# A change to a kernel

A Trainium2 kernel in raw Bass. Each change is traced through the code before it is run; then its result is given, and at the end why.

## The inputs

From the reference program:

~~~python
kernel_name = 'mk_xattn_seq_d1_seqx_r2_59d396'
~~~

The reference program's inputs, by name, type and shape:

~~~text
x: float32 [16, 100, 640]
ctx_768: float32 [16, 722, 384]
L0_xattn_Wq: float32 [640, 640]
L0_xattn_Wk: float32 [384, 640]
L0_xattn_Wv: float32 [384, 640]
L0_xattn_Wq_ca: float32 [4, 640]
L0_xattn_Wk_ca: float32 [384, 640]
L0_xattn_Wv_ca: float32 [384, 640]
L0_xattn_Wout: float32 [640, 640]
L0_xattn_b_out: float32 [640]
~~~

## The kernel

This version passes the check below. Parts that the changes do not touch are left out, as marked.

~~~python
from contextlib import ExitStack
import concourse.bass as bass
from concourse import mybir
F32 = mybir.dt.float32
F32R = mybir.dt.float32r
ALU = mybir.AluOpType
ACT = mybir.ActivationFunctionType
AX = mybir.AxisListType
B, S, H = 16, 100, 640
HEADS = 8
D = H // HEADS
C = 384
T = 4
KEYS = 722 - T
# ... lines 15 to 20 stand in the diff
KT = 6
KP = (KEYS + KT - 1) // KT
KPAD = KT * KP
HALF = KPAD // 2
MT = (R + 127) // 128
RH = R // 2
GT = 4 * S
# ... lines 28 to 31 left out
def raw(ap):
    return ap.bitcast(F32)
def wait_apart(eng, sem, value, passed):
    eng.wait_ge(sem, value)
    eng.sem_inc(passed, 1)
def products(a, b):
    return ((a[0], b[0]), (a[0], b[1]), (a[1], b[0]))
def build(nc, x, xT, encT, encN, caT, asel, Wq, WqT, WkT, Wv, WqcaBD, Wkca, Wvca, Wout, bout, out):
    q_d = nc.dram_tensor("q_split", [2, H, NT], F32R).ap()
    g_d = nc.dram_tensor("g_split", [2, HT, NT], F32R).ap()
    wk_d = nc.dram_tensor("wk_split", [2, H, C], F32R).ap()
# ... lines 43 to 53 stand in the diff
        project_queries(nc, xT, Wq, WqcaBD, q_d, g_d)
        attend(nc, Wv_s, ident, headmask, wbig, x, encT, encN, asel, q_d, g_d, wk_d, wo_d, v2_d, m_d, hs_d)
        project_out(nc, wbig, x, bout, hs_d, out)
def prepare_weights(nc, wbig, Wv_s, ident, headmask, caT, WqT, WkT, Wv, Wkca, Wvca, Wout,
                    wk_d, wo_d, v2_d, m_d):
    with ExitStack() as ctx:
        def sb(name, shape, dt=F32):
            return ctx.enter_context(nc.sbuf_tensor(name, shape, dt))
        def sem(name):
            return ctx.enter_context(nc.semaphore(name))
# ... lines 64 to 89 left out
        v2 = [sb(f"v2_{p}", [B * T, H], F32R) for p in "hl"]
        M = [sb(f"M_{p}", [D, B, HEADS, HT], F32R) for p in "hl"]
        psum = [ctx.enter_context(nc.psum_tensor(f"psw{j}", [128, 512], F32)) for j in range(4)]
        s_raw = [sem(f"s_raw{j}") for j in range(RING)]
        s_hi, s_lo = sem("s_hi"), sem("s_lo")
        s_const = sem("s_const")
# ... lines 96 to 98 left out
        s_st = sem("s_st")
# ... lines 100 to 103 left out
        with nc.Block() as block:
            @block.sync
            def _(sp):
# ... lines 107 to 122 left out
                for p in range(2):
                    sp.dma_start(raw(m_d[p].rearrange("b d n -> d b n")),
                                 raw(M[p][:, :, :, :].rearrange("d b a n -> d b (a n)"))).then_inc(s_st, 16)
                sp.wait_ge(s_st, 16 * STORES)
            @block.gpsimd
            def _(pool):
                nc.gpsimd.memset(ident[:, :], 0.0).then_inc(s_const, 1)
                nc.gpsimd.memset(headmask[:, :], 1.0).then_inc(s_const, 1)
# ... lines 131 to 141 stand in the diff
                return psum[h1 % 4][0:D, :].rearrange("d (h b t) -> d h b t", h=HEADS, b=B)
            @block.scalar
            def _(act):
                def high(k):
                    n = order[k]
                    act.wait_ge(s_raw[k % RING], 16 * (k // RING + 1))
                    nc.scalar.activation(split[n][0], rawview(n), ACT.Copy).then_inc(s_hi, 1)
# ... lines 149 to 165 left out
                def low(k):
                    n = order[k]
                    dve.wait_ge(s_hi, k + 1)
                    nc.vector.tensor_tensor(split[n][1], rawview(n), split[n][0], ALU.subtract).then_inc(s_lo, 1)
# ... lines 170 to 216 left out
def project_queries(nc, xT, Wq, WqcaBD, q_d, g_d):
    with ExitStack() as ctx:
        def sb(name, shape, dt=F32):
            return ctx.enter_context(nc.sbuf_tensor(name, shape, dt))
        def sem(name):
            return ctx.enter_context(nc.semaphore(name))
# ... lines 223 to 231 left out
        ps = [ctx.enter_context(nc.psum_tensor(f"psq{j}", [128, 512], F32)) for j in range(NP)]
        s_w, s_whi, s_wlo, s_xr = sem("s_w"), sem("s_whi"), sem("s_wlo"), sem("s_xr")
        s_xhi, s_xlo, s_q, s_qhi, s_qlo, s_qst = (sem(n) for n in ("s_xhi", "s_xlo", "s_q", "s_qhi", "s_qlo", "s_qst"))
        s_pass = sem("s_pass")
        STORES = 4
        x_view = xT.rearrange("(c p) n -> p c n", p=128)
        with nc.Block() as block:
# ... lines 239 to 243 left out
                def store(g):
                    wait_apart(sp, s_qlo, NP * g + NP, s_pass)
                    for p in range(2):
                        sp.dma_start(raw(q_d[p].rearrange("(c p) n -> p c n", p=128)[:, :, bass.ds(g * GT, GT)]),
                                     raw(qs[p][:, :, :])).then_inc(s_qst, 16)
                        sp.dma_start(raw(g_d[p][:, bass.ds(g * GT, GT)]), raw(gs[p][:, :])).then_inc(s_qst, 16)
# ... lines 250 to 293 left out
            def _(pe):
                pe.wait_ge(s_wlo, 2)
                def group(g, first):
                    for j in range(NP):
# ... lines 298 to 300 left out
                        M = 128 if j < FT else HT
# ... lines 302 to 312 left out
def attend(nc, Wv_s, ident, headmask, wbig, x, encT, encN, asel, q_d, g_d, wk_d, wo_d, v2_d, m_d, hs_d):
    with ExitStack() as ctx:
        def sb(name, shape, dt=F32):
            return ctx.enter_context(nc.sbuf_tensor(name, shape, dt))
        def pair(name, shape):
            return [sb(f"{name}_{p}", shape, F32R) for p in "hl"]
        def sem(name):
            return ctx.enter_context(nc.semaphore(name))
        PRING = 3
# ... lines 322 to 324 left out
        eT, eN = pair("encT", [128, CT, KEYS]), pair("encN", [KP, KT, C])
        qk = pair("qk", [128, CT, R])
        P = [sb(f"probs{j}", [128, KPAD]) for j in range(PRING)]
# ... lines 328 to 345 stand in the diff
        wk = wbig[0:STK, :, 0:HEADS * C].rearrange("p a (h c) -> p a h c", h=HEADS)
        psS = [ctx.enter_context(nc.psum_tensor(f"psS{j}", [128, 2, 512], F32)) for j in range(2)]
        psT = ctx.enter_context(nc.psum_tensor("psT", [128, 2, 512], F32))
# ... lines 349 to 356 stand in the diff
        def tile_in(m):
            return psS[m % 2][0:rows(m), :, 0:HALF]
        def tile_exp(m):
# ... lines 360 to 367 left out
        with nc.Block() as block:
            @block.sync
            def _(sp):
                def load_ahead(b, first=False):
                    def free(name, n):
                        if not first:
                            wait_apart(sp, s[name], n, s["passed_sp"])
                    free("qkp", 6 * b)
                    for p in range(2):
                        q3 = q_d[p].rearrange("(h d) n -> d h n", d=D)[:, :, bass.ds(b * S, S)]
                        sp.dma_start(raw(qst[p][0:D, :, :]), raw(q3)).then_inc(s["qin"], 16)
                        qh = q_d[0].rearrange("(h d) n -> d h n", d=D)[p * EX:(p + 1) * EX, :, bass.ds(b * S, S)]
                        sp.dma_start(raw(qst[p][D:STK, :, :]), raw(qh)).then_inc(s["qin"], 16)
# ... lines 381 to 389 stand in the diff
                    sp.dma_start(xr[:, :], x[bass.ds(b, 1)].rearrange("o p j -> (o p) j")).then_inc(s["xin"], 16)
                    free("b2c", b)
                    for p in range(2):
                        sp.dma_start(raw(Ms[p][:, :, :].rearrange("d a n -> d (a n)")),
                                     raw(m_d[p][bass.ds(b, 1)].rearrange("o d n -> (o d) n"))).then_inc(s["min"], 16)
                    wait_apart(sp, s["encT"], b + 1, s["passed_sp"])
# ... lines 396 to 411 stand in the diff
                    sp.dma_start(raw(wk[D:STK, p]),
                                 raw(wk_d[1].rearrange("(h d) c -> d h c", d=D)[p * EX:(p + 1) * EX]))\
                      .then_inc(s["wkin"], 16)
                load_ahead(0, first=True)
                load_v2(0)
                with sp.Fori(0, B - 1) as i:
                    load_ahead(i + 1)
                    store_hs(i, 0)
                    wait_apart(sp, s["hsp"], 2 * i + 2, s["passed_sp"])
                    load_v2(i + 1)
                    store_hs(i, 1)
                for p in range(2):
# ... lines 424 to 447 stand in the diff
                    pool.wait_ge(s["xhi"], b + 1)
                    nc.gpsimd.tensor_tensor(xs[1][:, :], xr[:, :], xs[0][:, :], ALU.subtract).then_inc(s["xlo"], 1)
                    pool.wait_ge(s["rawT"], 16 * b + 16)
                    if not first:
                        wait_apart(pool, s["scores"], MT * b, s["passed_pool"])
# ... lines 453 to 457 left out
                    if not first:
                        wait_apart(pool, s["u"], 2 * CT * b, s["passed_pool"])
                    nc.gpsimd.tensor_copy(eN[0][:, :, :], rawN[:, :, :]).then_inc(s["encNhi"], 1)
# ... lines 461 to 472 stand in the diff
            @block.tensor
            def _(pe):
                def scores(i, m):
                    n = rows(m)
                    if m == 0:
                        pe.wait_ge(s["qklo"], 6 * i + 6)
# ... lines 479 to 481 left out
                    for half in range(2):
                        k0 = half * (KEYS - HALF)
                        j = 0
                        for c in range(CT):
                            for a, e in products(qk, eT):
                                mm = pe.matmul(psS[m % 2][0:n, half, 0:HALF], a[:, c, m * 128:m * 128 + n],
                                               e[:, c, k0:k0 + HALF], start=(j == 0), stop=(j == 3 * CT - 1))
                                j += 1
                    mm.then_inc(s["scores"], 1)
# ... lines 491 to 497 stand in the diff
                        mm = pe.transpose(psT[0:KP, k // 3, (k % 3) * 128:(k % 3 + 1) * 128],
                                          P[m % PRING][:, k * KP:(k + 1) * KP], ident[:, :])
                    mm.then_inc(s["pt"], 1)
                def context(i, u):
                    half, c = divmod(u, CT)
# ... lines 503 to 508 stand in the diff
                    if u >= 2:
                        pe.wait_ge(s["ulo"], 2 * CT * i + u - 1)
# ... lines 511 to 517 stand in the diff
                def queries(b, j, first=False):
                    half, c = divmod(j, CT)
                    if j == 0:
# ... lines 521 to 527 left out
                    for h in range(4):
                        for p in range(2):
                            mm = pe.matmul(qk_bank(j)[:, h * S:(h + 1) * S],
                                           wk[:, p, 4 * half + h, c * 128:(c + 1) * 128],
                                           qst[p][:, 4 * half + h, :], start=(p == 0), stop=(p == 1))
                    mm.then_inc(s["qkp"], 1)
                def values(i, half):
# ... lines 535 to 541 stand in the diff
                        j = 0
                        for c in range(CT):
# ... lines 544 to 560 stand in the diff
                    for h in range(HEADS):
                        mm = pe.transpose(psB[0:S, h // 4, (h % 4) * S:(h % 4 + 1) * S], P1[:, h, :], ident[0:S, 0:S])
                    mm.then_inc(s["b2t"], 1)
                def b2_values(i):
                    pe.wait_ge(s["p1lo"], i + 1)
                    pe.wait_ge(s["xlo"], i + 1)
                    for h in range(HEADS):
                        for j, (w, a) in enumerate(products(xs, P1T)):
                            mm = pe.matmul(psB[0:D, h // 4, (h % 4) * S:(h % 4 + 1) * S],
                                           w[:, h * D:(h + 1) * D], a[:, h, :], start=(j == 0), stop=(j == 2))
                    mm.then_inc(s["b2pv"], 1)
                def b2_scores2(i):
                    pe.wait_ge(s["hs1lo"], i + 1)
                    pe.wait_ge(s["min"], 32 * i + 32)
                    for h in range(HEADS):
                        for j, (a, w) in enumerate(products([t[:, h // 4, (h % 4) * S:(h % 4 + 1) * S] for t in hs1T],
                                                            [t[:, h, :] for t in Ms])):
                            mm = pe.matmul(psB[0:S, 0, 0:HT], a, w, start=(h == 0 and j == 0),
                                           stop=(h == HEADS - 1 and j == 2))
# ... lines 580 to 586 stand in the diff
                    scores(i, 0)
                    b2_scores(i)
# ... lines 589 to 611 stand in the diff
                    context(i, 3)
# ... lines 613 to 620 stand in the diff
                    queries(0, j, first=True)
                with pe.Fori(0, B - 1) as i:
# ... lines 623 to 625 left out
            def _(act):
                def expo(i, m):
                    n = rows(m)
                    act.wait_ge(s["negmax"], MT * i + m + 1)
                    if m >= PRING:
                        act.wait_ge(s["pt"], MT * i + m - PRING + 1)
                    nc.scalar.activation(P[m % PRING][0:n, 0:KEYS].rearrange("p (a k) -> p a k", a=2), tile_exp(m),
                                         ACT.Exp, bias=negmax[0:n, m:m + 1],
                                         accum_out=total[0:n, m:m + 1]).then_inc(s["exp"], 1)
                def pt_high(i, m):
                    n = rows(m)
                    act.wait_ge(s["pt"], MT * i + m + 1)
                    nc.scalar.activation(
                        PT[0][:, :, m * 128:m * 128 + n].rearrange("p (a k) n -> p a k n", a=2),
                        psT[0:KP, :, 0:384].rearrange("p a (k n) -> p a k n", k=3)[:, :, :, 0:n],
                        ACT.Copy).then_inc(s["pthi"], 1)
                def u_high(i, u):
# ... lines 643 to 658 stand in the diff
                def b2_pt_high(i):
                    act.wait_ge(s["b2t"], i + 1)
                    nc.scalar.activation(P1T[0][:, :, :].rearrange("p (a h) j -> p a (h j)", a=2),
                                         psB[0:S, :, 0:RH], ACT.Copy).then_inc(s["p1hi"], 1)
                def b2_hs_high(i):
                    act.wait_ge(s["b2pv"], i + 1)
                    nc.scalar.activation(hs1T[0], psB[0:D, :, 0:RH], ACT.Copy).then_inc(s["hs1hi"], 1)
                def b2_exp2(i):
                    act.wait_ge(s["c2sub"], i + 1)
# ... lines 668 to 709 stand in the diff
                with act.Fori(0, B - 1) as i:
                    batch(i)
                batch(B - 1, last=True)
            @block.vector
            def _(dve):
                def rowmax(i, m):
                    n = rows(m)
                    dve.wait_ge(s["scores"], MT * i + m + 1)
                    nc.vector.tensor_reduce(negmax[0:n, m:m + 1], tile_in(m), AX.XY, ALU.max,
                                            negate=True).then_inc(s["negmax"], 1)
                def norm(i, m):
# ... lines 721 to 726 left out
                def pt_low(i, m):
                    n = rows(m)
                    dve.wait_ge(s["pthi"], MT * i + m + 1)
                    o = [PT[p][:, :, m * 128:m * 128 + n].rearrange("p (a k) n -> p a k n", a=2) for p in range(2)]
                    nc.vector.tensor_tensor(
                        o[1], psT[0:KP, :, 0:384].rearrange("p a (k n) -> p a k n", k=3)[:, :, :, 0:n], o[0],
# ... lines 733 to 739 stand in the diff
                    cols = slice(half * RH, (half + 1) * RH)
# ... lines 741 to 750 stand in the diff
                    nc.vector.tensor_reduce(st1[:, 0, :].rearrange("p (a h) -> p a h", a=2), v, AX.X, ALU.max,
                                            negate=True).then_inc(s["b2max"], 1)
                    dve.wait_ge(s["b2max"], i + 1)
# ... lines 754 to 757 left out
                def b2_norm(i):
                    dve.wait_ge(s["b2exp"], i + 1)
                    nc.vector.tensor_reduce(st1[:, 1, :], P1[:, :, :], AX.X, ALU.add).then_inc(s["b2sum"], 1)
# ... lines 761 to 767 left out
                def b2_pt_low(i):
                    dve.wait_ge(s["p1hi"], i + 1)
                    o = [P1T[p][:, :, :].rearrange("p (a h) j -> p a (h j)", a=2) for p in range(2)]
                    nc.vector.tensor_tensor(o[1], psB[0:S, :, 0:RH], o[0], ALU.subtract).then_inc(s["p1lo"], 1)
                def b2_hs_low(i):
                    dve.wait_ge(s["hs1hi"], i + 1)
                    nc.vector.tensor_tensor(hs1T[1], psB[0:D, :, 0:RH], hs1T[0], ALU.subtract).then_inc(s["hs1lo"], 1)
                def b2_less_max2(i):
                    dve.wait_ge(s["b2c"], i + 1)
                    v = psB[0:S, 0, 0:HT].rearrange("p (h t) -> p h t", h=HEADS)
                    nc.vector.tensor_reduce(st2[:, 0, :], v, AX.X, ALU.max, negate=True).then_inc(s["c2max"], 1)
                    dve.wait_ge(s["c2max"], i + 1)
                    nc.vector.tensor_tensor(
                        P2[:, :, :], v, st2[:, 0, :].rearrange("p (h o) -> p h o", o=1).to_broadcast([S, HEADS, T]),
                        ALU.add).then_inc(s["c2sub"], 1)
                def b2_norm2(i):
                    dve.wait_ge(s["b2exp2"], i + 1)
                    nc.vector.tensor_reduce(st2[:, 1, :], P2[:, :, :], AX.X, ALU.add).then_inc(s["c2sum"], 1)
                    dve.wait_ge(s["c2sum"], i + 1)
# ... lines 787 to 845 stand in the diff
                    batch(i)
                batch(B - 1, last=True)
def project_out(nc, wbig, x, bout, hs_d, out):
# ... lines 849 to 891 stand in the diff
                        k = 0
                        for c in range(FT):
                            for a, w in products(hsT[j], wo):
                                mm = pe.matmul(ps[j][0:n, half, 0:HW], a[:, c, 0:n], w[:, c, half * HW:(half + 1) * HW],
                                               start=(k == 0), stop=(k == 3 * FT - 1))
                                k += 1
                    mm.then_inc(s_mm, 1)
                tile(0, 0, first=True)
                tile(0, 1, first=True)
                with pe.Fori(1, FULL // 2) as r:
                    tile(r, 0)
                    tile(r, 1)
# ... lines 904 to 935 stand in the diff
    import concourse.bacc as _bacc
    from concourse import mybir as _mybir
    from concourse.bass_utils import run_bass_kernel_spmd as _run
    x = _np.asarray(x)
    ctx = _np.asarray(ctx_768)
    Wq, Wk = _np.asarray(L0_xattn_Wq), _np.asarray(L0_xattn_Wk)
    Wq_ca = _np.asarray(L0_xattn_Wq_ca)
    enc, ca = ctx[:, :KEYS], ctx[:, KEYS:]
    encN = _np.zeros((B, KPAD, C), x.dtype)
    encN[:, :KEYS] = enc
    picked = _np.linspace(0, C - 1, S).astype(_np.int64)
# ... lines 947 to 949 left out
    laid = {
        "x": x,
        "xT": x.reshape(NT, H).T,
# ... lines 953 to 959 stand in the diff
        "Wv": L0_xattn_Wv,
        "WqcaBD": wg,
# ... lines 962 to 976 left out
~~~

## The check

Each version is built for the chip and then run in the instruction-level simulator with its race detector on. The run must end, and the outputs must be finite and agree with the reference within bounds. A version can fail by a data race, a semaphore race, a deadlock, NaN or inf, wrong values, a read of memory that it has not written, or a refusal by the build. The simulator fills memory that was never written with NaN and refuses most reads of bytes that still belong to an earlier tile.

## Change 1, to the kernel above

~~~diff
--- before.py
+++ after.py
@@ -15,6 +15,7 @@
 NT = B * S
 R = HEADS * S
 HT = HEADS * T
+ST = 3 * HT
 SCALE = float(D) ** -0.5
 CT = C // 128
 FT = H // 128
@@ -43,11 +44,11 @@
     wo_d = nc.dram_tensor("wo_split", [2, 128, FT * H], F32R).ap()
     v2_d = nc.dram_tensor("v2_split", [2, B, T, H], F32R).ap()
     m_d = nc.dram_tensor("m_split", [2, B, D, HEADS * HT], F32R).ap()
-    hs_d = nc.dram_tensor("hs_split", [2, H, NT], F32R).ap()
+    hs_d = nc.dram_tensor("hs_all", [H, NT], F32).ap()
     with ExitStack() as keep:
         Wv_s = [keep.enter_context(nc.sbuf_tensor(f"Wv_{p}", [128, CT, H], F32R)) for p in "hl"]
         ident = keep.enter_context(nc.sbuf_tensor("ident", [128, 128], F32))
-        headmask = keep.enter_context(nc.sbuf_tensor("headmask", [HT, HEADS], F32))
+        headmask = keep.enter_context(nc.sbuf_tensor("headmask", [ST, HEADS], F32))
         wbig = keep.enter_context(nc.sbuf_tensor("wbig", [128, 2, FT * H], F32R))
         prepare_weights(nc, wbig, Wv_s, ident, headmask, caT, WqT, WkT, Wv, Wkca, Wvca, Wout,
                         wk_d, wo_d, v2_d, m_d)
@@ -131,11 +132,15 @@
                 pool.wait_ge(s_const, 2)
                 nc.gpsimd.affine_select(out=ident[:, :], in_=ident[:, :], compare_op=ALU.not_equal, fill=1.0,
                                         base=0, pattern=[[-1, 128]], channel_multiplier=1).then_inc(s_const, 1)
-                nc.gpsimd.affine_select(out=headmask[:, :], in_=headmask[:, :], compare_op=ALU.is_ge, fill=0.0,
-                                        base=0, pattern=[[-T, HEADS]], channel_multiplier=1).then_inc(s_const, 1)
-                pool.wait_ge(s_const, 4)
-                nc.gpsimd.affine_select(out=headmask[:, :], in_=headmask[:, :], compare_op=ALU.is_ge, fill=0.0,
-                                        base=T - 1, pattern=[[T, HEADS]], channel_multiplier=-1).then_inc(s_const, 1)
+                done = 3
+                for k in range(3):
+                    block = headmask[k * HT:(k + 1) * HT, :]
+                    for op in (dict(base=0, pattern=[[-T, HEADS]], channel_multiplier=1),
+                               dict(base=T - 1, pattern=[[T, HEADS]], channel_multiplier=-1)):
+                        pool.wait_ge(s_const, done)
+                        nc.gpsimd.affine_select(out=block, in_=block, compare_op=ALU.is_ge, fill=0.0,
+                                                **op).then_inc(s_const, 1)
+                        done += 1
             def m_view(p, h1):
                 return M[p][:, :, h1, :].rearrange("d b (h t) -> d h b t", h=HEADS)
             def ps_m(h1):
@@ -328,18 +333,19 @@
         PT = pair("PT", [KP, KT, R])
         UT = pair("UT", [128, CT, RH])
         qst = pair("qstack", [STK, HEADS, S])
-        hs = pair("hs", [D, 2, RH])
+        hs = sb("hs", [D, 2, RH])
         negmax, total, inv = sb("negmax", [128, MT]), sb("total", [128, MT]), sb("inv", [128, MT])
         xr, xs = sb("x_raw", [S, H]), pair("x", [S, H])
-        ar, As = sb("a_raw", [HT, S]), pair("a", [HT, S])
-        g = pair("g_in", [HT, S])
-        gbd = pair("gbd", [HT, HEADS, S])
-        v2 = pair("v2bd", [HT, H])
+        ar, As = sb("a_raw", [ST, S]), sb("a", [ST, S], F32R)
+        g = sb("g_in", [ST, S], F32R)
+        gbd = sb("gbd", [ST, HEADS, S], F32R)
+        v2 = sb("v2bd", [ST, H], F32R)
         Ms = pair("Min", [D, HEADS, HT])
         P1 = sb("P1", [S, HEADS, S])
         P1T = pair("P1T", [S, HEADS, S])
         P2 = sb("P2", [S, HEADS, T])
-        P2T = pair("P2T", [HT, S])
+        P2x3 = sb("P2x3", [S, 3, HEADS, T])
+        P2T = sb("P2T", [ST, S], F32R)
         st1 = sb("st1", [S, 3, HEADS])
         st2 = sb("st2", [S, 3, HEADS])
         hs1T = [UT[p][0:D, 0:2, :] for p in range(2)]
@@ -349,8 +355,8 @@
         psB = ctx.enter_context(nc.psum_tensor("psB", [128, 2, 512], F32))
         names = """rawT rawN qin gin ain xin v2in min wkin hsout woin
             scores pt u qkp hsp b2s b2t b2pv b2c b2t2
-            exp pthi uhi qkhi hshi b2exp p1hi hs1hi b2exp2 p2hi
-            negmax inv norm ptlo ulo qklo hslo b2max b2sub b2sum b2inv b2norm p1lo hs1lo
+            exp pthi uhi qkhi b2exp p1hi hs1hi b2exp2 p2hi
+            negmax inv norm ptlo ulo qklo hs b2max b2sub b2sum b2inv b2norm p1lo hs1lo
             c2max c2sub c2sum c2inv c2norm p2lo ready passed_sp passed_pool
             encThi encT encNhi encN gbd ahi a xhi xlo v2bd""".split()
         s = {n: sem("s_" + n) for n in names}
@@ -381,9 +387,10 @@
                     free("encN", b)
                     sp.dma_start(rawT[:, :, :], encT[bass.ds(b, 1)].rearrange("o (c p) k -> p (o c) k", p=128))\
                       .then_inc(s["rawT"], 16)
-                    free("gbd", 2 * b)
-                    for p in range(2):
-                        sp.dma_start(raw(g[p][:, :]), raw(g_d[p][:, bass.ds(b * S, S)])).then_inc(s["gin"], 16)
+                    free("gbd", b)
+                    for k, p in enumerate((0, 1, 0)):
+                        sp.dma_start(raw(g[k * HT:(k + 1) * HT, :]), raw(g_d[p][:, bass.ds(b * S, S)]))\
+                          .then_inc(s["gin"], 16)
                     free("a", b)
                     sp.dma_start(ar[:, :], asel[bass.ds(b, 1)].rearrange("o p j -> (o p) j")).then_inc(s["ain"], 16)
                     free("xlo", b)
@@ -396,16 +403,13 @@
                     sp.dma_start(rawN[:, :, :], encN[bass.ds(b, 1)].rearrange("o (k p) c -> p (o k) c", p=KP))\
                       .then_inc(s["rawN"], 16)
                 def load_v2(b):
-                    for p in range(2):
-                        src = v2_d[p][bass.ds(b, 1)].rearrange("o t n -> (o t) n")
-                        for h in range(HEADS):
-                            sp.dma_start(raw(v2[p][h * T:(h + 1) * T, :]), raw(src)).then_inc(s["v2in"], 16)
+                    for k, p in enumerate((0, 0, 1)):
+                        src = v2_d[p][bass.ds(b, 1)].to_broadcast([HEADS, T, H])
+                        sp.dma_start(raw(v2[k * HT:(k + 1) * HT, :]), raw(src)).then_inc(s["v2in"], 16)
                 def store_hs(b, half):
-                    wait_apart(sp, s["hslo"], 2 * b + half + 2, s["passed_sp"])
-                    for p in range(2):
-                        dst = hs_d[p].rearrange("(a h d) n -> a d h n", a=2, d=D)[half][:, :, bass.ds(b * S, S)]
-                        sp.dma_start(raw(dst), raw(hs[p][:, half, :].rearrange("d (h n) -> d h n", h=4)))\
-                          .then_inc(s["hsout"], 16)
+                    wait_apart(sp, s["hs"], 2 * b + half + 2, s["passed_sp"])
+                    dst = hs_d.rearrange("(a h d) n -> a d h n", a=2, d=D)[half][:, :, bass.ds(b * S, S)]
+                    sp.dma_start(dst, hs[:, half, :].rearrange("d (h n) -> d h n", h=4)).then_inc(s["hsout"], 16)
                 for p in range(2):
                     sp.dma_start(raw(wk[0:D, p]), raw(wk_d[0].rearrange("(h d) c -> d h c", d=D)))\
                       .then_inc(s["wkin"], 16)
@@ -424,24 +428,25 @@
                     sp.dma_start(raw(wbig[:, p, :]), raw(wo_d[p])).then_inc(s["woin"], 16)
                 store_hs(B - 1, 0)
                 store_hs(B - 1, 1)
-                sp.wait_ge(s["hsout"], 1 + 16 * 4 * B)
+                sp.wait_ge(s["hsout"], 1 + 16 * 2 * B)
                 sp.wait_ge(s["woin"], 32)
             @block.gpsimd
             def _(pool):
                 def split_inputs(b, first=False):
-                    pool.wait_ge(s["gin"], 32 * b + 32)
+                    pool.wait_ge(s["gin"], 48 * b + 48)
                     if not first:
                         pool.wait_ge(s["b2s"], b)
-                    for p in range(2):
-                        nc.gpsimd.tensor_tensor(
-                            gbd[p][:, :, :], g[p][:, :].rearrange("p (o j) -> p o j", o=1).to_broadcast([HT, HEADS, S]),
-                            headmask[:, :].rearrange("p (h o) -> p h o", o=1).to_broadcast([HT, HEADS, S]),
-                            ALU.mult).then_inc(s["gbd"], 1)
+                    nc.gpsimd.tensor_tensor(
+                        gbd[:, :, :], g[:, :].rearrange("p (o j) -> p o j", o=1).to_broadcast([ST, HEADS, S]),
+                        headmask[:, :].rearrange("p (h o) -> p h o", o=1).to_broadcast([ST, HEADS, S]),
+                        ALU.mult).then_inc(s["gbd"], 1)
                     wait_apart(pool, s["ain"], 16 * b + 16, s["passed_pool"])
-                    nc.gpsimd.tensor_copy(As[0][:, :], ar[:, :]).then_inc(s["ahi"], 1)
+                    nc.gpsimd.tensor_copy(As[:, :], ar[:, :]).then_inc(s["ahi"], 1)
                     pool.wait_ge(s["ahi"], b + 1)
-                    nc.gpsimd.tensor_tensor(As[1][:, :], ar[:, :], As[0][:, :], ALU.subtract).then_inc(s["a"], 1)
-                    pool.wait_ge(s["xin"], 16 * b + 16)
+                    low = slice(2 * HT, ST)
+                    nc.gpsimd.tensor_tensor(As[low, :], ar[low, :], As[low, :], ALU.subtract).then_inc(s["a"], 1)
+                    pool.wait_ge(s["a"], b + 1)
+                    wait_apart(pool, s["xin"], 16 * b + 16, s["passed_pool"])
                     if not first:
                         wait_apart(pool, s["b2pv"], b, s["passed_pool"])
                     nc.gpsimd.tensor_copy(xs[0][:, :], xr[:, :]).then_inc(s["xhi"], 1)
@@ -461,12 +466,11 @@
                     pool.wait_ge(s["encNhi"], b + 1)
                     nc.gpsimd.tensor_tensor(eN[1][:, :, :], rawN[:, :, :], eN[0][:, :, :], ALU.subtract)\
                       .then_inc(s["encN"], 1)
-                    pool.wait_ge(s["v2in"], 16 * 2 * HEADS * (b + 1))
-                    for p in range(2):
-                        v = v2[p][:, :].rearrange("p (h d) -> p h d", h=HEADS)
-                        nc.gpsimd.tensor_tensor(
-                            v, v, headmask[:, :].rearrange("p (h o) -> p h o", o=1).to_broadcast([HT, HEADS, D]),
-                            ALU.mult).then_inc(s["v2bd"], 1)
+                    pool.wait_ge(s["v2in"], 48 * b + 48)
+                    v = v2[:, :].rearrange("p (h d) -> p h d", h=HEADS)
+                    nc.gpsimd.tensor_tensor(
+                        v, v, headmask[:, :].rearrange("p (h o) -> p h o", o=1).to_broadcast([ST, HEADS, D]),
+                        ALU.mult).then_inc(s["v2bd"], 1)
                 split_inputs(0, first=True)
                 with pool.Fori(1, B) as b:
                     split_inputs(b)
@@ -491,7 +495,7 @@
                 def turn(i, m):
                     pe.wait_ge(s["norm"], MT * i + m + 1)
                     if m == 0:
-                        pe.wait_ge(s["hslo"], 2 * i + 1)
+                        pe.wait_ge(s["hs"], 2 * i + 1)
                     else:
                         pe.wait_ge(s["ptlo"], MT * i + m)
                     for k in range(KT):
@@ -503,6 +507,7 @@
                     if u == 0:
                         pe.wait_ge(s["encN"], i + 1)
                         pe.wait_ge(s["ptlo"], MT * i + (RH + 127) // 128)
+                    if u == 1:
                         pe.wait_ge(s["p2lo"], i + 1)
                     if u == CT:
                         pe.wait_ge(s["ptlo"], MT * i + MT)
@@ -511,7 +516,7 @@
                     j = 0
                     for k in range(KT):
                         for e, a in products(eN, PT):
-                            mm = pe.matmul(psB[:, u % 2, 0:RH], e[:, k, c * 128:(c + 1) * 128],
+                            mm = pe.matmul(psB[:, (u + 1) % 2, 0:RH], e[:, k, c * 128:(c + 1) * 128],
                                            a[:, k, half * RH:(half + 1) * RH], start=(j == 0), stop=(j == 3 * KT - 1))
                             j += 1
                     mm.then_inc(s["u"], 1)
@@ -535,7 +540,7 @@
                     pe.wait_ge(s["ulo"], 2 * CT * i + CT * (half + 1))
                     if half == 0:
                         pe.wait_ge(s["ptlo"], MT * i + MT)
-                        pe.wait_ge(s["v2bd"], 2 * i + 2)
+                        pe.wait_ge(s["v2bd"], i + 1)
                     for h in range(4):
                         hh = slice((4 * half + h) * D, (4 * half + h + 1) * D)
                         o = psT[0:D, half, h * S:(h + 1) * S]
@@ -544,17 +549,15 @@
                             for w, a in products(Wv_s, UT):
                                 pe.matmul(o, w[:, c, hh], a[:, c, h * S:(h + 1) * S], start=(j == 0), stop=False)
                                 j += 1
-                        for j, (w, a) in enumerate(products(v2, P2T)):
-                            mm = pe.matmul(o, w[:, hh], a[:, :], start=False, stop=(j == 2))
+                        mm = pe.matmul(o, v2[:, hh], P2T[:, :], start=False, stop=True)
                     mm.then_inc(s["hsp"], 1)
                 def b2_scores(i):
-                    pe.wait_ge(s["gbd"], 2 * i + 2)
+                    pe.wait_ge(s["gbd"], i + 1)
                     pe.wait_ge(s["a"], i + 1)
                     for half in range(2):
-                        for j, (a, e) in enumerate(products(As, gbd)):
-                            mm = pe.matmul(psB[0:S, half, 0:RH], a[:, :],
-                                           e[:, 4 * half:4 * half + 4, :].rearrange("p h j -> p (h j)"),
-                                           start=(j == 0), stop=(j == 2))
+                        mm = pe.matmul(psB[0:S, half, 0:RH], As[:, :],
+                                       gbd[:, 4 * half:4 * half + 4, :].rearrange("p h j -> p (h j)"),
+                                       start=True, stop=True)
                     mm.then_inc(s["b2s"], 1)
                 def b2_turn(i):
                     pe.wait_ge(s["b2norm"], i + 1)
@@ -580,7 +583,7 @@
                     mm.then_inc(s["b2c"], 1)
                 def b2_turn2(i):
                     pe.wait_ge(s["c2norm"], i + 1)
-                    pe.transpose(psB[0:HT, 0, 0:S], P2[:, :, :].rearrange("p h t -> p (h t)"),
+                    pe.transpose(psB[0:ST, 0, 0:S], P2x3[:, :, :, :].rearrange("p k h t -> p (k h t)"),
                                  ident[0:S, 0:S]).then_inc(s["b2t2"], 1)
                 def batch(i, last=False):
                     ahead = (lambda j: None) if last else (lambda j: queries(i + 1, j))
@@ -589,23 +592,23 @@
                     scores(i, 1)
                     scores(i, 2)
                     turn(i, 0)
-                    b2_turn(i)
                     scores(i, 3)
                     turn(i, 1)
-                    b2_values(i)
+                    b2_turn(i)
                     scores(i, 4)
                     turn(i, 2)
-                    b2_scores2(i)
+                    b2_values(i)
                     scores(i, 5)
                     turn(i, 3)
+                    b2_scores2(i)
                     scores(i, 6)
                     turn(i, 4)
+                    context(i, 0)
                     b2_turn2(i)
                     turn(i, 5)
-                    context(i, 0)
-                    turn(i, 6)
                     ahead(0)
                     context(i, 1)
+                    turn(i, 6)
                     ahead(1)
                     context(i, 2)
                     ahead(2)
@@ -613,8 +616,8 @@
                     values(i, 0)
                     ahead(3)
                     context(i, 4)
+                    context(i, 5)
                     ahead(4)
-                    context(i, 5)
                     ahead(5)
                     values(i, 1)
                 for j in range(2 * CT):
@@ -643,16 +646,16 @@
                     act.wait_ge(s["u"], 2 * CT * i + u + 1)
                     if u == CT:
                         act.wait_ge(s["hsp"], 2 * i + 1)
-                    nc.scalar.activation(UT[0][:, u % CT, :], psB[:, u % 2, 0:RH], ACT.Copy).then_inc(s["uhi"], 1)
+                    nc.scalar.activation(UT[0][:, u % CT, :], psB[:, (u + 1) % 2, 0:RH], ACT.Copy).then_inc(s["uhi"], 1)
                 def qk_high(b, j):
                     half, c = divmod(j, CT)
                     act.wait_ge(s["qkp"], 6 * b + j + 1)
                     nc.scalar.activation(qk[0][:, c, half * RH:(half + 1) * RH], qk_bank(j),
                                          ACT.Copy).then_inc(s["qkhi"], 1)
-                def hs_high(i, half):
+                def hs_out(i, half):
                     act.wait_ge(s["hsp"], 2 * i + half + 1)
-                    act.wait_ge(s["hsout"], 64 * i + 1)
-                    nc.scalar.activation(hs[0][:, half, :], psT[0:D, half, 0:RH], ACT.Copy).then_inc(s["hshi"], 1)
+                    act.wait_ge(s["hsout"], 32 * i + 1)
+                    nc.scalar.activation(hs[:, half, :], psT[0:D, half, 0:RH], ACT.Copy).then_inc(s["hs"], 1)
                 def b2_exp(i):
                     act.wait_ge(s["b2sub"], i + 1)
                     nc.scalar.activation(P1[:, :, :], P1[:, :, :], ACT.Exp).then_inc(s["b2exp"], 1)
@@ -668,42 +671,42 @@
                     nc.scalar.activation(P2[:, :, :], P2[:, :, :], ACT.Exp).then_inc(s["b2exp2"], 1)
                 def b2_pt2_high(i):
                     act.wait_ge(s["b2t2"], i + 1)
-                    nc.scalar.activation(P2T[0][:, :], psB[0:HT, 0, 0:S], ACT.Copy).then_inc(s["p2hi"], 1)
+                    nc.scalar.activation(P2T[:, :], psB[0:ST, 0, 0:S], ACT.Copy).then_inc(s["p2hi"], 1)
                 def batch(i, last=False):
                     ahead = (lambda j: None) if last else (lambda j: qk_high(i + 1, j))
                     expo(i, 0)
                     expo(i, 1)
                     b2_exp(i)
+                    pt_high(i, 0)
                     expo(i, 2)
-                    pt_high(i, 0)
+                    pt_high(i, 1)
+                    expo(i, 3)
                     b2_pt_high(i)
-                    expo(i, 3)
-                    pt_high(i, 1)
+                    pt_high(i, 2)
+                    expo(i, 4)
                     b2_hs_high(i)
-                    expo(i, 4)
-                    pt_high(i, 2)
+                    pt_high(i, 3)
+                    expo(i, 5)
                     b2_exp2(i)
-                    expo(i, 5)
-                    pt_high(i, 3)
+                    pt_high(i, 4)
                     expo(i, 6)
-                    pt_high(i, 4)
+                    u_high(i, 0)
                     b2_pt2_high(i)
                     pt_high(i, 5)
-                    u_high(i, 0)
-                    pt_high(i, 6)
                     ahead(0)
                     u_high(i, 1)
+                    pt_high(i, 6)
                     ahead(1)
                     u_high(i, 2)
                     ahead(2)
                     u_high(i, 3)
-                    hs_high(i, 0)
+                    hs_out(i, 0)
                     ahead(3)
                     u_high(i, 4)
+                    u_high(i, 5)
                     ahead(4)
-                    u_high(i, 5)
                     ahead(5)
-                    hs_high(i, 1)
+                    hs_out(i, 1)
                 nc.scalar.activation(st2[:, 2, :], ident[0:S, 0:HEADS], ACT.Copy).then_inc(s["hsout"], 1)
                 for j in range(2 * CT):
                     qk_high(0, j)
@@ -733,7 +736,7 @@
                         ALU.subtract).then_inc(s["ptlo"], 1)
                 def u_low(i, u):
                     dve.wait_ge(s["uhi"], 2 * CT * i + u + 1)
-                    nc.vector.tensor_tensor(UT[1][:, u % CT, :], psB[:, u % 2, 0:RH], UT[0][:, u % CT, :],
+                    nc.vector.tensor_tensor(UT[1][:, u % CT, :], psB[:, (u + 1) % 2, 0:RH], UT[0][:, u % CT, :],
                                             ALU.subtract).then_inc(s["ulo"], 1)
                 def qk_low(b, j):
                     half, c = divmod(j, CT)
@@ -741,10 +744,6 @@
                     dve.wait_ge(s["qkhi"], 6 * b + j + 1)
                     nc.vector.tensor_tensor(qk[1][:, c, cols], qk_bank(j), qk[0][:, c, cols],
                                             ALU.subtract).then_inc(s["qklo"], 1)
-                def hs_low(i, half):
-                    dve.wait_ge(s["hshi"], 2 * i + half + 1)
-                    nc.vector.tensor_tensor(hs[1][:, half, :], psT[0:D, half, 0:RH], hs[0][:, half, :],
-                                            ALU.subtract).then_inc(s["hslo"], 1)
                 def b2_less_max(i):
                     dve.wait_ge(s["b2s"], i + 1)
                     v = heads4(psB[0:S, :, 0:RH])
@@ -787,59 +786,58 @@
                     nc.vector.reciprocal(st2[:, 2, :], st2[:, 1, :]).then_inc(s["c2inv"], 1)
                     dve.wait_ge(s["c2inv"], i + 1)
                     nc.vector.tensor_tensor(
-                        P2[:, :, :], P2[:, :, :],
-                        st2[:, 2, :].rearrange("p (h o) -> p h o", o=1).to_broadcast([S, HEADS, T]),
+                        P2x3[:, :, :, :], P2[:, :, :].rearrange("p (o h) t -> p o h t", o=1).to_broadcast([S, 3, HEADS, T]),
+                        st2[:, 2, :].rearrange("p (o h u) -> p o h u", o=1, u=1).to_broadcast([S, 3, HEADS, T]),
                         ALU.mult).then_inc(s["c2norm"], 1)
                 def b2_pt2_low(i):
                     dve.wait_ge(s["p2hi"], i + 1)
-                    nc.vector.tensor_tensor(P2T[1][:, :], psB[0:HT, 0, 0:S], P2T[0][:, :],
+                    low = slice(HT, 2 * HT)
+                    nc.vector.tensor_tensor(P2T[low, :], psB[low, 0, 0:S], P2T[low, :],
                                             ALU.subtract).then_inc(s["p2lo"], 1)
                 def batch(i, last=False):
                     ahead = (lambda j: None) if last else (lambda j: qk_low(i + 1, j))
                     rowmax(i, 0)
                     norm(i, 0)
+                    rowmax(i, 1)
                     b2_less_max(i)
-                    rowmax(i, 1)
                     norm(i, 1)
-                    b2_norm(i)
                     rowmax(i, 2)
                     pt_low(i, 0)
                     norm(i, 2)
-                    b2_pt_low(i)
+                    b2_norm(i)
                     rowmax(i, 3)
                     pt_low(i, 1)
                     norm(i, 3)
-                    b2_hs_low(i)
+                    b2_pt_low(i)
                     rowmax(i, 4)
                     pt_low(i, 2)
                     norm(i, 4)
-                    b2_less_max2(i)
+                    b2_hs_low(i)
                     rowmax(i, 5)
                     pt_low(i, 3)
                     norm(i, 5)
-                    b2_norm2(i)
+                    b2_less_max2(i)
                     rowmax(i, 6)
                     pt_low(i, 4)
                     norm(i, 6)
+                    b2_norm2(i)
+                    u_low(i, 0)
                     b2_pt2_low(i)
                     pt_low(i, 5)
-                    u_low(i, 0)
-                    pt_low(i, 6)
                     ahead(0)
                     u_low(i, 1)
+                    pt_low(i, 6)
                     ahead(1)
                     u_low(i, 2)
                     ahead(2)
                     u_low(i, 3)
-                    hs_low(i, 0)
                     ahead(3)
                     u_low(i, 4)
+                    u_low(i, 5)
                     ahead(4)
-                    u_low(i, 5)
                     ahead(5)
-                    hs_low(i, 1)
                 for j in range(PRING):
-                    nc.vector.memset(P[j][:, KEYS:KPAD], 0.0).then_inc(s["hslo" if j == 0 else "ready"], 1)
+                    nc.vector.memset(P[j][:, KEYS:KPAD], 0.0).then_inc(s["hs" if j == 0 else "ready"], 1)
                 for j in range(2 * CT):
                     qk_low(0, j)
                 with dve.Fori(0, B - 1) as i:
@@ -849,43 +847,69 @@
     with ExitStack() as ctx:
         def sb(name, shape, dt=F32):
             return ctx.enter_context(nc.sbuf_tensor(name, shape, dt))
+        def sem(name):
+            return ctx.enter_context(nc.semaphore(name))
         FULL, REST = divmod(NT, 128)
         HW = H // 2
         wo = [wbig[:, p, :].rearrange("p (c n) -> p c n", c=FT) for p in range(2)]
+        hsr = [sb(f"hsT_raw{j}", [128, FT, 128]) for j in range(2)]
         hsT = [[sb(f"hsT{j}_{p}", [128, FT, 128], F32R) for p in "hl"] for j in range(2)]
         xin = [sb(f"x_in{j}", [128, H]) for j in range(2)]
         res = [sb(f"res{j}", [128, H]) for j in range(2)]
         bias = sb("bias", [128, H])
         ps = [ctx.enter_context(nc.psum_tensor(f"pso{j}", [128, 2, 512], F32)) for j in range(2)]
-        s_b = ctx.enter_context(nc.semaphore("s_bias"))
-        s_pass = ctx.enter_context(nc.semaphore("s_passed_out"))
-        s_in = [ctx.enter_context(nc.semaphore(f"s_in{j}")) for j in range(2)]
-        s_mm, s_sum, s_res = (ctx.enter_context(nc.semaphore(n)) for n in ("s_mm", "s_sum", "s_res"))
-        s_st = [ctx.enter_context(nc.semaphore(f"s_store{j}")) for j in range(2)]
+        s_b, s_hi, s_lo, s_mm, s_sum, s_res, s_pass = (
+            sem(n) for n in ("s_bias", "s_hs_hi", "s_hs_lo", "s_mm", "s_sum", "s_res", "s_passed_out"))
+        s_in, s_x, s_st = ([sem(f"{n}{j}") for j in range(2)] for n in ("s_in", "s_x_in", "s_store"))
         x2, out2 = x.rearrange("b s n -> (b s) n"), out.rearrange("b s n -> (b s) n")
         with nc.Block() as block:
             @block.sync
             def _(sp):
                 def load(r, j, n=128):
-                    t0 = (2 * r + j) * 128
-                    for p in range(2):
-                        sp.dma_start(raw(hsT[j][p][:, :, 0:n]),
-                                     raw(hs_d[p].rearrange("(c p) n -> p c n", p=128)[:, :, bass.ds(t0, n)]))\
-                          .then_inc(s_in[j], 16)
-                    sp.dma_start(xin[j][0:n, :], x2[bass.ds(t0, n), :]).then_inc(s_in[j], 16)
+                    sp.dma_start(hsr[j][:, :, 0:n],
+                                 hs_d.rearrange("(c p) n -> p c n", p=128)[:, :, bass.ds((2 * r + j) * 128, n)])\
+                      .then_inc(s_in[j], 16)
                 load(0, 0)
+                load(0, 1)
                 sp.dma_start(bias[:, :], bout.rearrange("(o n) -> o n", o=1).to_broadcast([128, H])).then_inc(s_b, 16)
-                load(0, 1)
                 with sp.Fori(1, FULL // 2) as r:
                     for j in range(2):
-                        wait_apart(sp, s_res, 2 * r + j - 1, s_pass)
+                        wait_apart(sp, s_lo, 2 * r + j - 1, s_pass)
                         load(r, j)
-                sp.wait_ge(s_res, FULL - 1)
+                sp.wait_ge(s_lo, FULL - 1)
                 load(FULL // 2, 0, REST)
+            @block.scalar
+            def _(act):
+                def load_x(r, j, n=128):
+                    act.dma_start(xin[j][0:n, :], x2[bass.ds((2 * r + j) * 128, n), :]).then_inc(s_x[j], 16)
+                def high(r, j, n=128, first=False):
+                    act.wait_ge(s_in[j], 16 * r + 16)
+                    if not first:
+                        act.wait_ge(s_mm, 2 * r + j - 1)
+                    nc.scalar.activation(hsT[j][0][:, :, 0:n], hsr[j][:, :, 0:n], ACT.Copy).then_inc(s_hi, 1)
+                def store(r, j, n=128):
+                    act.wait_ge(s_res, 2 * r + j + 1)
+                    act.dma_start(out2[bass.ds((2 * r + j) * 128, n), :], res[j][0:n, :]).then_inc(s_st[j], 16)
+                load_x(0, 0)
+                load_x(0, 1)
+                high(0, 0, first=True)
+                high(0, 1, first=True)
+                with act.Fori(0, FULL // 2 - 1) as r:
+                    for j in range(2):
+                        store(r, j)
+                        load_x(r + 1, j)
+                        high(r + 1, j)
+                store(FULL // 2 - 1, 0)
+                load_x(FULL // 2, 0, REST)
+                high(FULL // 2, 0, REST)
+                store(FULL // 2 - 1, 1)
+                store(FULL // 2, 0, REST)
+                act.wait_ge(s_st[0], 16 * (FULL // 2 + 1))
+                act.wait_ge(s_st[1], 16 * (FULL // 2))
             @block.tensor
             def _(pe):
                 def tile(r, j, n=128, first=False):
-                    pe.wait_ge(s_in[j], 48 * r + 48)
+                    pe.wait_ge(s_lo, 2 * r + j + 1)
                     if not first:
                         pe.wait_ge(s_sum, 2 * r + j - 1)
                     for half in range(2):
@@ -904,32 +928,34 @@
                 tile(FULL // 2, 0, REST)
             @block.vector
             def _(dve):
-                def tile(r, j, n=128, first=False):
+                def low(r, j, n=128):
+                    dve.wait_ge(s_hi, 2 * r + j + 1)
+                    nc.vector.tensor_tensor(hsT[j][1][:, :, 0:n], hsr[j][:, :, 0:n], hsT[j][0][:, :, 0:n],
+                                            ALU.subtract).then_inc(s_lo, 1)
+                def finish(r, j, n=128, first=False):
                     dve.wait_ge(s_mm, 2 * r + j + 1)
                     if not first:
                         dve.wait_ge(s_st[j], 16 * r)
                     v = [t[0:n, :].rearrange("p (a k) -> p a k", a=2) for t in (res[j], bias, xin[j])]
                     nc.vector.tensor_tensor(v[0], ps[j][0:n, :, 0:HW], v[1], ALU.add).then_inc(s_sum, 1)
                     dve.wait_ge(s_sum, 2 * r + j + 1)
+                    dve.wait_ge(s_x[j], 16 * r + 16)
                     nc.vector.tensor_tensor(v[0], v[0], v[2], ALU.add).then_inc(s_res, 1)
+                low(0, 0)
+                low(0, 1)
                 dve.wait_ge(s_b, 16)
-                tile(0, 0, first=True)
-                tile(0, 1, first=True)
-                with dve.Fori(1, FULL // 2) as r:
-                    tile(r, 0)
-                    tile(r, 1)
-                tile(FULL // 2, 0, REST)
-            @block.scalar
-            def _(act):
-                def store(r, j, n=128):
-                    act.wait_ge(s_res, 2 * r + j + 1)
-                    act.dma_start(out2[bass.ds((2 * r + j) * 128, n), :], res[j][0:n, :]).then_inc(s_st[j], 16)
-                with act.Fori(0, FULL // 2) as r:
-                    store(r, 0)
-                    store(r, 1)
-                store(FULL // 2, 0, REST)
-                act.wait_ge(s_st[0], 16 * (FULL // 2 + 1))
-                act.wait_ge(s_st[1], 16 * (FULL // 2))
+                finish(0, 0, first=True)
+                low(1, 0)
+                finish(0, 1, first=True)
+                low(1, 1)
+                with dve.Fori(1, FULL // 2 - 1) as r:
+                    for j in range(2):
+                        finish(r, j)
+                        low(r + 1, j)
+                finish(FULL // 2 - 1, 0)
+                low(FULL // 2, 0, REST)
+                finish(FULL // 2 - 1, 1)
+                finish(FULL // 2, 0, REST)
 def kernel(x, ctx_768, L0_xattn_Wq, L0_xattn_Wk, L0_xattn_Wv, L0_xattn_Wq_ca, L0_xattn_Wk_ca, L0_xattn_Wv_ca,
            L0_xattn_Wout, L0_xattn_b_out):
     import numpy as _np
@@ -953,7 +979,7 @@
         "encT": enc.transpose(0, 2, 1),
         "encN": encN,
         "caT": ca.reshape(B * T, C).T,
-        "asel": _np.tile(ca[:, :, picked], (1, HEADS, 1)),
+        "asel": _np.tile(ca[:, :, picked], (1, 3 * HEADS, 1)),
         "Wq": Wq,
         "WqT": Wq.T,
         "WkT": Wk.T,
~~~

### Trace

1. The hunks, in order.
- `ST = 3 * HT` = 96. `hs_d` becomes one F32 tensor; `headmask` is [96, 8], masked in three 32-partition blocks with `s_const` waits.
- `hs` single; `As`, `g`, `gbd`, `v2`, `P2T` become single 96-partition F32R stacks; new `P2x3`. Semaphores `hshi`, `hslo` give way to `hs`.
- SP: three `g` loads; `load_v2` three broadcast DMAs; `store_hs` one DMA; final `hsout` count.
- Pool: one `gbd` product; `As` low block computed in place; one `v2` mask.
- PE: `turn` waits on `hs`; the `p2lo` wait moves from u == 0 to u == 1; context banks flip to `(u + 1) % 2`; stacked matmuls; batch reordered.
- ACT, DVE: bank flip, `hs_out`, `P2x3`, in-place `P2T` low block, `hs_low` removed, batch reordered.
- `project_out`: raw load, split by ACT and DVE, x loaded by ACT. Host: `asel` tiled to 96 rows.

2. Mask counts. Memsets give `s_const` 2, the ident select 3; six selects wait on 3 to 8, each after the previous one. Does the channel index restart at 0 in the blocks at partitions 32 and 64? The Trainium skill does not say; with an absolute index blocks 1 and 2 would be zeroed, dropping only the low-part terms. Beyond these selects, `headmask` is read only in `attend`, a later block. `block = headmask[...]` is local to the pool function and does not shadow the outer name for `@block.scalar`.

3. Stacking. `As` = (hi, hi, lo), `g` = (0, 1, 0) = (hi, lo, hi): hi·hi + hi·lo + lo·hi. `v2` = (hi, hi, lo), `P2T` = (hi, lo, hi): the same three terms. Contraction 96 ≤ 128. The transpose input is [100, 96], output `psB[0:96, 0, 0:100]`. `P2T[low]` and `psB[low]` both start at 32; `As[low]` and `ar[low]` both at 64. `b2_pt2_low` has one PSUM input, which is allowed.

4. Counts. `gin`: 3 × 16 = 48 per batch, matching `48 * b + 48`. `gbd`, `v2bd`: one per batch, waits `i + 1`. `v2in`: 48. `load_v2(i + 1)` follows `hsp >= 2i + 2`, so `values(i, 1)` has finished reading `v2`. The source `v2_d[p][ds(b, 1)]` is [1, T, H], broadcast to [8, 4, 640], 32 rows, and a repeated source is legal per the Trainium skill, "DMA: Bandwidth & Descriptors". `As` rewrite: `b2s >= b` precedes it. `g` reload: `free("gbd", b)`.

5. `hsout`. Two stores per batch give 32; final `1 + 16 * 2 * B` = 513. `hs_out(i, half)` waits `32 * i + 1`: i = 1 needs 33, both batch-0 stores. Can a batch-i store fill the count early? `store_hs(i, 0)` needs `hs >= 2i + 2`, which is `hs_out(i, 0)`, issued after its own wait passed. For `hs_out(i, 1)` the wait was already met by the earlier one on ACT. Closed.

6. `hs`. DVE memset gives 1, each `hs_out` one more. `turn(i, 0)` waits `2i + 1`: i = 0 the memset of `P[0]`, i = 1 value 3 = `hs_out(0, 1)`, the last reader of `psT`. `store_hs(b, 1)` waits `2b + 3` = `hs_out(b, 1)`. Increments come from two engines: could ACT's first increment precede the memset? `hs_out(0, 0)` needs `hsp >= 1`, after `turn(0, 0)`, which needed `hs >= 1`. Ordered. Removing `hs_low` drops only its `hshi` wait; no other reader of `psT` there.

7. `psB` banks. `context(i, 0)` now writes bank 1, before `b2_turn2`. Last bank-1 readers: `b2_hs_high`, `b2_hs_low` (`psB[0:D, :, 0:RH]`). `b2_scores2` waits `hs1lo >= i + 1` and precedes it on PE, so that is closed. `b2_turn2` writes bank 0 after `c2norm`, which follows `b2_less_max2` on DVE through `c2sub`, `b2exp2`. `context(i, 1)` writes bank 0 after `p2lo`, the last reader. u = 2 writes bank 1 after `ulo >= 6i + 1` (`u_low(i, 0)`); u = 5 writes bank 0 after `ulo >= 6i + 4`. Each pair is covered.

8. `hs1T` aliases `UT[p][0:D, 0:2, :]`. `u_high(i, 0)` writes `UT[0][:, 0]` after `u >= 6i + 1`. Is `b2_scores2`, the reader, done? `context(i, 0)` follows it on PE, and the Trainium skill, "TensorE: Matmul & The Clock Gate", states matmuls complete in program order. `b2_hs_high` follows `b2pv`, issued after `values(i - 1, 1)` on PE. Closed.

9. Next batch. `b2_scores(i + 1)` writes both banks; `values(i, 1)` before it waits `ulo >= 6i + 6`. `b2_turn` waits `b2norm`, after `b2_less_max` on DVE. The `qk_bank` definition is left out.

10. Deadlock walk, one batch. PE `scores(0)`, `b2_scores`, `scores(1)`, `scores(2)`; the `psS` reuse wait is left out and presumably needs `expo(0)`, which ACT runs first. `turn(0)` needs `norm(0)`. ACT: `expo 1`, `b2_exp` (needs `b2_less_max`, DVE after `rowmax 1`), `pt_high 0`, `expo 2` (DVE `rowmax 2` after `norm 1`). `scores(3)` needs `expo 1`. `turn(1)` needs `pt_low 0`. DVE `norm 2`, `b2_norm`, then `b2_turn`. ACT `pt_high 1`, `expo 3` (`pt >= 1`), `b2_pt_high`. `scores 4`, `turn 2` (`pt_low 1`), `b2_values` (`b2_pt_low` after `norm 3`, available). The pattern repeats to `turn 4`, needing `pt_low 3`. DVE then `norm 5`, `b2_less_max2`, `rowmax 6`, `pt_low 4`; ACT `expo 5`, `b2_exp2`, `pt_high 4`, `expo 6`. `context 0` needs `ptlo >= 7i + 4`. `b2_turn2` needs `b2_norm2`, after `norm 6`, whose `expo 6` needs `pt >= 4`. `turn 5` needs `pt_low 4`. ACT `u_high 0`, `b2_pt2_high`, `pt_high 5` match. `context 1` needs `p2lo`; `turn 6` needs `pt_low 5`; `context 3` needs `pt_low 6`, which DVE runs after `u_low 1`. The tail orders agree on all three engines. No cycle.

11. `ahead(0)` overwrites `qk` while scores read it? All seven `scores` precede it on PE. `context 0` to `2` read `PT` columns 0:400, tiles 0 to 3; `pt_high 4` writes 512:640, disjoint.

12. `P2x3`. `b2_norm2(i + 1)` rewrites it; `b2_turn2(i)` finished before `b2c(i + 1)`, which DVE waits on. `P2T` rewrite follows `b2t2(i + 1)`, after `values(i, 1)`.

13. `project_out`: FULL = 12, REST = 64, tile t = 2r + j. SP reload of `hsr[j]` waits `s_lo >= t - 1`, the low of tile t − 2, which followed its high. Last: t = 12 waits 11. `high` waits `s_in[j] >= 16r + 16` (inner r is the passed r + 1) and `s_mm >= t - 1`, freeing `hsT[j]`; `low` follows through `s_hi`. `load_x(r + 1, j)` follows `store`'s wait `s_res >= t + 1`, freeing `xin[j]`. `finish` waits `s_st[j] >= 16r`; tile 12 needs 96, six stores on j = 0, done by `store(5, 0)`. Order: DVE low0, low1, finish0, low2, finish1, low3, finish2; ACT store0, high2, store1, high3. `low2` needs `high2`, needing `s_res >= 1` from finish0, earlier. Lows: 2 + 2 + 8 + 1 = 13; highs: 2 + 10 + 1 = 13. Finals 112 and 96 match. Partial tile reads only columns 0:64, all written.

14. Space: `hs` halves, the pairs become singles, `P2x3` adds 384 B; no growth in `attend`.

15. Weighing. No printed line gives a race or cycle. Remaining risks lie in builder handling of the broadcast `v2` DMA, the in-place F32R writes and the offset `affine_select`. The riskiest new access is `context(i, 1)` writing bank 0 over the `P2T` transpose, closed by `pe.wait_ge(s["p2lo"], i + 1)`. The version is expected to pass.

Verdict before the run: it passes the check (chance of passing: 66 in 100).

### Result

The version passed the check.

## Why change 1 passed

A near version failed with a data race:

~~~text
RaceCondition: Serialization hazard (Pool instruction with Q7 core 0 reading SBUF partitions 64-79 then Pool instruction with Q7 core 4 reading SBUF partitions 64-79): the earlier instruction is Pool instruction #18 and engine Pool is only synchronized with Pool instructions through #17 when the current instruction issues; two Q7 cores both reading, or both writing, the same 16 SBUF partitions at the same time can corrupt data and hang the Pool engine (seen on trn2 hardware). Make the Pool engine wait for the earlier instruction's completion before it issues the current one.
Earlier instruction:
[cut]
~~~

From that version to this one:

~~~diff
--- before.py
+++ after.py
@@ -446,5 +446,6 @@
                     low = slice(2 * HT, ST)
                     nc.gpsimd.tensor_tensor(As[low, :], ar[low, :], As[low, :], ALU.subtract).then_inc(s["a"], 1)
-                    pool.wait_ge(s["xin"], 16 * b + 16)
+                    pool.wait_ge(s["a"], b + 1)
+                    wait_apart(pool, s["xin"], 16 * b + 16, s["passed_pool"])
                     if not first:
                         wait_apart(pool, s["b2pv"], b, s["passed_pool"])
~~~

The easiest break is the new in-place low part on Pool, `tensor_tensor(As[low, :], ar[low, :], As[low, :], ...)` with `low = slice(2 * HT, ST)`, partitions 64 to 95. The next Pool instruction is `tensor_copy(xs[0][:, :], xr[:, :])` over partitions 0 to 99. `pool.wait_ge(s["a"], b + 1)` holds it until the subtract has completed.

Without that line the near version failed; the other line that differs, `wait_apart` on `xin`, adds only a `sem_inc` and waits for nothing more. The message names Q7 core 0 reading partitions 64-79, then core 4 reading them, likely the subtract (#18) and then the copy. The `xin` and `b2pv` waits do not cover the subtract. The deciding rule comes from the message: two cores must not both read, or both write, the same 16 partitions unsynchronized.

The Trainium skill, "GPSIMD Engine Reference", agrees that consecutive Pool instructions do not synchronize the cores.

The original kernel had no such wait. There the subtract started at partition 0, so each of its partitions, 0 to 31, was likely served by the same core in both instructions. A run on the chip: not run.

The trace in hindsight. Steps 7, 10 and 13 carried the forecast, and their counts hold (13 lows, 13 highs, finals 112 and 96; 513 in step 5).

The trace missed the risk that the near version exposes. Step 1 omitted the new `pool.wait_ge(s["a"], b + 1)`, and step 3 noted the start at 64 without checking the next Pool instruction. Step 15's list of remaining risks leaves it out too.

Steps 9 and 10 touched left-out lines (`qk_bank`, the `psS` reuse wait). The pass shows that build and simulator accept the broadcast `v2` DMA, the in-place F32R writes and the offset `affine_select`. It does not settle step 2's index doubt, since zeroed low-part terms might stay within bounds.

To carry over. When a change gives a Pool instruction an operand starting above partition 0, check that the Pool instructions before and after it on those partitions are separated from it by a wait on a completion semaphore or by a drain, even when they touch different tensors.
